# Extra Pool-queue waits after loop waits, and a spacer write on the Vector engine in the chunk sums of a two-layer MetaFormer kernel

A Trainium2 kernel in raw Bass, reviewed for correctness before it was run.

## The reference

~~~python
import numpy as np
import jax
import jax.numpy as jnp
def _softmax(x, axis=-1):
    return jax.nn.softmax(x, axis=axis)
def _gelu(x):
    return jax.nn.gelu(x, approximate=True)
def _silu(x):
    return jax.nn.silu(x)
def _sigmoid(x):
    return jax.nn.sigmoid(x)
def _layernorm(x, axis=-1, eps=1e-05):
    m = jnp.mean(x, axis=axis, keepdims=True)
    v = jnp.var(x, axis=axis, keepdims=True)
    return (x - m) / jnp.sqrt(v + eps)
def _scatter_add(tgt, idx, src, axis=0):
    return tgt.at[idx].add(src)
def _segment_sum(src, seg, n):
    return jax.ops.segment_sum(src, seg, n)
kernel_name = 'mk_metaformer_d2_conv_nchw512_r4_33ca97'
def setup_inputs(seed: int=0):
    np.random.seed(seed)
    _w = jnp.asarray
    def _rec_inputs():
        import jax
        import jax.numpy as jnp
        _gk = jax.random.key(seed)
        x = 7.22e-05 + 1 * jax.random.normal(jax.random.fold_in(_gk, 1), (16, 128, 32, 32), jnp.float32)
        return x
    x = _rec_inputs()
    def _L0_conv_setup():
        import jax, jax.numpy as jnp
        import numpy as np
        H = W = 32
        C = 128
        RED = 16
        def make_gus(v=1.5):
            idx = np.arange(H, dtype=np.float64)
            d2 = (idx[:, None] - idx[None, :]) ** 2
            g1 = np.exp(-d2 / (2.0 * v * v))
            g = np.einsum('ix,ky->ikxy', g1, g1) / (2.0 * np.pi * v * v)
            g = g / g.sum(axis=(2, 3), keepdims=True)
            return jnp.asarray(g.reshape(H * W, H, W), dtype=jnp.float32)
        def _patches3(img, h, w):
            ps = [img[:, :, dy:dy + h, dx:dx + w] for dy in range(3) for dx in range(3)]
            return jnp.stack(ps, axis=-1)
        key = jax.random.key(seed)
        ks = jax.random.split(key, 6)
        b = 16
        return {'x': jax.random.normal(ks[0], (b, C, H, W), dtype=jnp.float32), 'se_w1': jax.random.normal(ks[1], (C // RED, C), dtype=jnp.float32) * 0.02, 'se_b1': jnp.zeros((C // RED,), dtype=jnp.float32), 'se_w2': jax.random.normal(ks[2], (C, C // RED), dtype=jnp.float32) * 0.02, 'se_b2': jnp.zeros((C,), dtype=jnp.float32), 'down_w': jax.random.normal(ks[3], (C, 2 * C), dtype=jnp.float32) * 0.02, 'gus': make_gus(1.5)}
    _L0_conv_all = _L0_conv_setup()
    _L0_conv_in = {k: v for k, v in _L0_conv_all.items() if k in ('se_w1', 'se_b1', 'se_w2', 'se_b2', 'down_w', 'gus')}
    del _L0_conv_all
    def _L0_ffn_setup():
        import jax, jax.numpy as jnp
        import numpy as np
        NUM_EXPERTS = 8
        TOP_K = 2
        key = jax.random.key(seed)
        ks = jax.random.split(key, 6)
        B, S, D, F, E = (2, 512, 128, 384, NUM_EXPERTS)
        scale = 0.02
        return {'x': jax.random.normal(ks[0], (B, S, D), dtype=jnp.float32), 'Wg': jax.random.normal(ks[1], (D, E), dtype=jnp.float32) * scale, 'W1': jax.random.normal(ks[2], (E, D, F), dtype=jnp.float32) * scale, 'W2': jax.random.normal(ks[3], (E, F, D), dtype=jnp.float32) * scale, 'W3': jax.random.normal(ks[4], (E, D, F), dtype=jnp.float32) * scale, 'b3': jax.random.normal(ks[5], (E, F), dtype=jnp.float32) * scale}
    _L0_ffn_all = _L0_ffn_setup()
    _L0_ffn_in = {k: v for k, v in _L0_ffn_all.items() if k in ('Wg', 'W1', 'W2', 'W3', 'b3')}
    del _L0_ffn_all
    def _L1_conv_setup():
        import jax, jax.numpy as jnp
        import numpy as np
        from jax import lax
        DW_HASH_CH = 1337
        DW_HASH_KH = 7919
        DW_HASH_KW = 2971
        DW_HASH_LAYER = 104729
        SIGN_HASH_A = 4099
        SIGN_HASH_B = 6151
        SIGN_HASH_C = 14887
        CHANNELS = 128
        KH, KW = (7, 7)
        CODEBOOK_SIZE = 1024
        LAYER_ID = 3
        STRIDE = (1, 1)
        PADDING = ((3, 3), (3, 3))
        def _hash_tables():
            ch = np.arange(CHANNELS).reshape(CHANNELS, 1, 1)
            kh = np.arange(KH).reshape(1, KH, 1)
            kw = np.arange(KW).reshape(1, 1, KW)
            idx = (ch * DW_HASH_CH + kh * DW_HASH_KH + kw * DW_HASH_KW + LAYER_ID * DW_HASH_LAYER) % CODEBOOK_SIZE
            bits = (ch * SIGN_HASH_A + kh * SIGN_HASH_B + kw * SIGN_HASH_C + LAYER_ID * (SIGN_HASH_A + 29)) % 2
            signs = bits.astype(np.float32) * 2.0 - 1.0
            return (jnp.asarray(idx), jnp.asarray(signs))
        _IDX, _SIGNS = _hash_tables()
        key = jax.random.key(seed)
        k1, k2 = jax.random.split(key)
        x = jax.random.normal(k1, (16, CHANNELS, 24, 24), dtype=jnp.float32)
        codebook = jax.random.normal(k2, (CODEBOOK_SIZE,), dtype=jnp.float32) * 0.01
        bias = jnp.zeros((CHANNELS,), dtype=jnp.float32)
        return {'x': x, 'codebook': codebook, 'bias': bias}
    _L1_conv_all = _L1_conv_setup()
    _L1_conv_in = {k: v for k, v in _L1_conv_all.items() if k in ('codebook', 'bias')}
    del _L1_conv_all
    def _L1_ffn_setup():
        import jax, jax.numpy as jnp
        import numpy as np
        import math
        B, T, D = (4, 2048, 128)
        E, K, F = (8, 2, 512)
        CAP_FACTOR = 1.25
        key = jax.random.key(seed)
        ks = jax.random.split(key, 4)
        return {'x': jax.random.normal(ks[0], (B, T, D), jnp.float32), 'gate_w': jax.random.normal(ks[1], (E, D), jnp.float32) * 0.01, 'w1': jax.random.normal(ks[2], (E, D, F), jnp.float32) * (1.0 / np.sqrt(D)), 'b1': jnp.zeros((E, F), jnp.float32), 'w2': jax.random.normal(ks[3], (E, F, D), jnp.float32) * (1.0 / np.sqrt(F)), 'b2': jnp.zeros((E, D), jnp.float32)}
    _L1_ffn_all = _L1_ffn_setup()
    _L1_ffn_in = {k: v for k, v in _L1_ffn_all.items() if k in ('gate_w', 'w1', 'b1', 'w2', 'b2')}
    del _L1_ffn_all
    return {'x': x, 'L0_conv_se_w1': _L0_conv_in['se_w1'], 'L0_conv_se_b1': _L0_conv_in['se_b1'], 'L0_conv_se_w2': _L0_conv_in['se_w2'], 'L0_conv_se_b2': _L0_conv_in['se_b2'], 'L0_conv_down_w': _L0_conv_in['down_w'], 'L0_conv_gus': _L0_conv_in['gus'], 'L0_ffn_Wg': _L0_ffn_in['Wg'], 'L0_ffn_W1': _L0_ffn_in['W1'], 'L0_ffn_W2': _L0_ffn_in['W2'], 'L0_ffn_W3': _L0_ffn_in['W3'], 'L0_ffn_b3': _L0_ffn_in['b3'], 'L1_conv_codebook': _L1_conv_in['codebook'], 'L1_conv_bias': _L1_conv_in['bias'], 'L1_ffn_gate_w': _L1_ffn_in['gate_w'], 'L1_ffn_w1': _L1_ffn_in['w1'], 'L1_ffn_b1': _L1_ffn_in['b1'], 'L1_ffn_w2': _L1_ffn_in['w2'], 'L1_ffn_b2': _L1_ffn_in['b2']}
def reference(x, L0_conv_se_w1, L0_conv_se_b1, L0_conv_se_w2, L0_conv_se_b2, L0_conv_down_w, L0_conv_gus, L0_ffn_Wg, L0_ffn_W1, L0_ffn_W2, L0_ffn_W3, L0_ffn_b3, L1_conv_codebook, L1_conv_bias, L1_ffn_gate_w, L1_ffn_w1, L1_ffn_b1, L1_ffn_w2, L1_ffn_b2):
    import jax
    import jax.numpy as jnp
    def _L0_conv_ref(x, se_w1, se_b1, se_w2, se_b2, down_w, gus):
        import jax, jax.numpy as jnp
        import numpy as np
        H = W = 32
        C = 128
        RED = 16
        def make_gus(v=1.5):
            idx = np.arange(H, dtype=np.float64)
            d2 = (idx[:, None] - idx[None, :]) ** 2
            g1 = np.exp(-d2 / (2.0 * v * v))
            g = np.einsum('ix,ky->ikxy', g1, g1) / (2.0 * np.pi * v * v)
            g = g / g.sum(axis=(2, 3), keepdims=True)
            return jnp.asarray(g.reshape(H * W, H, W), dtype=jnp.float32)
        def _patches3(img, h, w):
            ps = [img[:, :, dy:dy + h, dx:dx + w] for dy in range(3) for dx in range(3)]
            return jnp.stack(ps, axis=-1)
        b, c, h, w = x.shape
        s = x.mean(axis=(2, 3))
        y = jax.nn.relu(s @ se_w1.T + se_b1)
        y = jax.nn.sigmoid(y @ se_w2.T + se_b2)
        out32 = x * y[:, :, None, None]
        gus_out = jnp.einsum('pyx,bcyx->bpc', gus, out32).reshape(b, c, h, w)
        sig = jax.nn.sigmoid(out32)
        sigp = _patches3(jnp.pad(sig, ((0, 0), (0, 0), (1, 1), (1, 1))), h, w)
        ffp = _patches3(jnp.pad(out32, ((0, 0), (0, 0), (1, 1), (1, 1))), h, w)
        logits = jnp.einsum('bcyx,bcyxk->byxk', sig, sigp) / c
        attn = jax.nn.softmax(logits, axis=-1)
        g2 = jnp.einsum('byxk,bcyxk->byxc', attn, ffp)
        out_csa = g2.reshape(b, c, h, w)
        cat = jnp.concatenate([gus_out, out_csa], axis=1)
        z = jnp.einsum('oi,biyx->boyx', down_w, cat)
        mu = z.mean(axis=(2, 3), keepdims=True)
        var = z.var(axis=(2, 3), keepdims=True)
        zn = (z - mu) * jax.lax.rsqrt(var + 1e-05)
        return jnp.where(zn >= 0, zn, 0.2 * zn)
    def _L0_ffn_ref(x, Wg, W1, W2, W3, b3):
        import jax, jax.numpy as jnp
        import numpy as np
        NUM_EXPERTS = 8
        TOP_K = 2
        logits = jnp.einsum('bsd,de->bse', x, Wg)
        top_logits, top_idx = jax.lax.top_k(logits, TOP_K)
        top_w = jax.nn.softmax(top_logits, axis=-1)
        onehot = jax.nn.one_hot(top_idx, NUM_EXPERTS, dtype=x.dtype)
        C = jnp.sum(onehot * top_w[..., None], axis=-2)
        h = jnp.einsum('bsd,edf->bsef', x, W1)
        g = jnp.einsum('bsd,edf->bsef', x, W3) + b3
        act = jax.nn.silu(h) * g
        out = jnp.einsum('bse,bsef,efd->bsd', C, act, W2)
        return out
    def _L1_conv_ref(x, codebook, bias):
        import jax, jax.numpy as jnp
        import numpy as np
        from jax import lax
        DW_HASH_CH = 1337
        DW_HASH_KH = 7919
        DW_HASH_KW = 2971
        DW_HASH_LAYER = 104729
        SIGN_HASH_A = 4099
        SIGN_HASH_B = 6151
        SIGN_HASH_C = 14887
        CHANNELS = 128
        KH, KW = (7, 7)
        CODEBOOK_SIZE = 1024
        LAYER_ID = 3
        STRIDE = (1, 1)
        PADDING = ((3, 3), (3, 3))
        def _hash_tables():
            ch = np.arange(CHANNELS).reshape(CHANNELS, 1, 1)
            kh = np.arange(KH).reshape(1, KH, 1)
            kw = np.arange(KW).reshape(1, 1, KW)
            idx = (ch * DW_HASH_CH + kh * DW_HASH_KH + kw * DW_HASH_KW + LAYER_ID * DW_HASH_LAYER) % CODEBOOK_SIZE
            bits = (ch * SIGN_HASH_A + kh * SIGN_HASH_B + kw * SIGN_HASH_C + LAYER_ID * (SIGN_HASH_A + 29)) % 2
            signs = bits.astype(np.float32) * 2.0 - 1.0
            return (jnp.asarray(idx), jnp.asarray(signs))
        _IDX, _SIGNS = _hash_tables()
        weight = codebook[_IDX] * _SIGNS.astype(codebook.dtype)
        weight = weight[:, None, :, :]
        out = lax.conv_general_dilated(x, weight, window_strides=STRIDE, padding=PADDING, dimension_numbers=('NCHW', 'OIHW', 'NCHW'), feature_group_count=CHANNELS)
        return out + bias[None, :, None, None]
    def _L1_ffn_ref(x, gate_w, w1, b1, w2, b2):
        import jax, jax.numpy as jnp
        import numpy as np
        import math
        B, T, D = (4, 2048, 128)
        E, K, F = (8, 2, 512)
        CAP_FACTOR = 1.25
        Bx, Tx, Dx = x.shape
        N = Bx * Tx
        C = math.ceil(CAP_FACTOR * N / E)
        xf = x.reshape(N, Dx)
        probs = jax.nn.softmax(xf @ gate_w.T, axis=-1)
        topk_vals, topk_idx = jax.lax.top_k(probs, K)
        topk_vals = topk_vals / topk_vals.sum(-1, keepdims=True)
        flat_e = topk_idx.reshape(N * K)
        onehot = jax.nn.one_hot(flat_e, E, dtype=jnp.int32)
        pos = jnp.cumsum(onehot, axis=0)[jnp.arange(N * K), flat_e] - 1
        keep = pos < C
        pos_safe = jnp.where(keep, pos, C)
        token_ids = jnp.repeat(jnp.arange(N), K)
        buf = jnp.zeros((E, C + 1, Dx), x.dtype).at[flat_e, pos_safe].set(xf[token_ids])
        expert_in = buf[:, :C]
        h = jax.nn.gelu(jnp.einsum('ecd,edf->ecf', expert_in, w1) + b1[:, None, :], approximate=False)
        expert_out = jnp.einsum('ecf,efd->ecd', h, w2) + b2[:, None, :]
        gathered = expert_out[flat_e, jnp.minimum(pos_safe, C - 1)]
        w = (topk_vals.reshape(N * K) * keep).astype(x.dtype)
        out = (gathered * w[:, None]).reshape(N, K, Dx).sum(axis=1)
        return out.reshape(Bx, Tx, Dx)
    def _gn(v, G=32, eps=1e-05):
        B_, C_, H_, W_ = v.shape
        g = v.reshape(B_, G, C_ // G, H_, W_)
        m = jnp.mean(g, axis=(2, 3, 4), keepdims=True)
        s = jnp.var(g, axis=(2, 3, 4), keepdims=True)
        return ((g - m) / jnp.sqrt(s + eps)).reshape(v.shape)
    def _ln_c(v, eps=1e-06):
        m = jnp.mean(v, axis=1, keepdims=True)
        s = jnp.var(v, axis=1, keepdims=True)
        return (v - m) / jnp.sqrt(s + eps)
    def _ln_t(v, eps=1e-05):
        m = jnp.mean(v, axis=-1, keepdims=True)
        s = jnp.var(v, axis=-1, keepdims=True)
        return (v - m) / jnp.sqrt(s + eps)
    def _to_tokens(v):
        B_, C_, H_, W_ = v.shape
        return v.reshape(B_, C_, H_ * W_).transpose(0, 2, 1)
    def _from_tokens(t, like):
        B_, C_, H_, W_ = like.shape
        return t.transpose(0, 2, 1).reshape(B_, C_, H_, W_)
    x = x + _L0_conv_ref(_ln_c(x), L0_conv_se_w1, L0_conv_se_b1, L0_conv_se_w2, L0_conv_se_b2, L0_conv_down_w, L0_conv_gus)
    t = _to_tokens(x)
    t = t + _L0_ffn_ref(_ln_t(t), L0_ffn_Wg, L0_ffn_W1, L0_ffn_W2, L0_ffn_W3, L0_ffn_b3)
    x = _from_tokens(t, x)
    x = x + _L1_conv_ref(_ln_c(x), L1_conv_codebook, L1_conv_bias)
    t = _to_tokens(x)
    t = t + _L1_ffn_ref(_ln_t(t), L1_ffn_gate_w, L1_ffn_w1, L1_ffn_b1, L1_ffn_w2, L1_ffn_b2)
    x = _from_tokens(t, x)
    return x
_drawn_inputs = setup_inputs
def setup_inputs(seed=0):
    import zlib
    import numpy as np
    out = dict(_drawn_inputs(seed))
    spreads = {'L0_conv_se_b1': (0.0, 0.8),
     'L0_conv_se_b2': (0.0, 0.1),
     'L1_conv_bias': (0.0, 0.1),
     'L1_ffn_b1': (0.0, 0.27),
     'L1_ffn_b2': (0.0, 0.1)}
    factors = {'L0_conv_se_w1': 24.281, 'L0_conv_se_w2': 7.394, 'L0_ffn_b3': 20.64}
    for name, (base, spread) in spreads.items():
        noise = np.random.default_rng([zlib.crc32(name.encode()), seed]).standard_normal(out[name].shape)
        drawn = base * np.exp(spread * noise) if base else spread * noise
        out[name] = jnp.asarray(drawn.astype(out[name].dtype))
    for name, factor in factors.items():
        out[name] = (out[name] * factor).astype(out[name].dtype)
    return out
~~~

## The kernel before

This version passed the check below.

Parts that the change does not touch are left out, as marked.

~~~python
from contextlib import ExitStack
import concourse.bass as bass
from concourse import mybir
F32 = mybir.dt.float32
I32 = mybir.dt.int32
U32 = mybir.dt.uint32
ALU = mybir.AluOpType
ACT = mybir.ActivationFunctionType
AX_X = mybir.AxisListType.X
P = 128
class Order:
    def __init__(self, eng, sem, visit, per):
        self.eng, self.sem, self.base, self.per, self.k = eng, sem, visit * per, per, 0
    def step(self, ins):
        ins.then_inc(self.sem, 1)
        self.k += 1
    def settle(self):
        self.eng.wait_ge(self.sem, self.base + self.k)
    def link(self, ins):
        self.step(ins)
        self.settle()
    def end(self):
        assert self.k == self.per, (self.sem, self.k, self.per)
RSQRT_LINKS = 10
# ... lines 25 to 49 left out
STAT_LINKS = 7
# ... lines 51 to 59 left out
B, C, HW = 16, 128, 1024
IMG = 32
NBLK = B * HW // P
KB = HW // P
PAIRS = B // 2
E8 = 8
WIN = 6 * IMG
XS_W = 132
HALO = HW + 2 * IMG
GROUPS = 2
GB = NBLK // GROUPS
F0 = 384
FC0 = F0 // P
RING = 4
TILES0 = -(-(2 * GB + E8 - 1) // RING) * RING
F1 = 512
FC1 = F1 // P
CAP = -(-5 * B * HW // (4 * E8))
CT = CAP // P
assert CT * P == CAP
QT = 4
ROW_W = 132
NOWHERE = 1 << 20
TOKENS = B * HW
KER = 7
CODES = 1024
CG = 8
NCG = C // CG
EDGE = KER // 2
DX = 2 * IMG - 1
def code_place(kh, kw):
    inverse = pow(1337 % CODES, -1, CODES)
    return (kh * 7919 + kw * 2971 + 3 * 104729) * inverse % CODES
def metaformer(nc, x, se_w1, se_b1, se_w2, se_b2, down_w, gus, moe_wg, moe_w1, moe_w2, moe_w3, moe_b3,
               codebook, conv_bias, gate_w, ffn_w1, ffn_b1, ffn_w2, ffn_b2, out):
    hid = se_w1.shape[0]
    with ExitStack() as ctx:
        sems = {}
        def sem(name):
            if name not in sems:
                sems[name] = ctx.enter_context(nc.semaphore(name))
            return sems[name]
        WORDS = 53200
        arena = Arena(ctx.enter_context(nc.sbuf_tensor("arena", [P, WORDS], F32)), WORDS)
        tp = [ctx.enter_context(nc.psum_tensor(f"tp{i}", [P, 1024], F32)) for i in range(2)]
        zp = [ctx.enter_context(nc.psum_tensor(f"zp{i}", [P, 512], F32)) for i in range(2)]
        gp = [ctx.enter_context(nc.psum_tensor(f"gp{i}", [P, 512], F32)) for i in range(2)]
        xt = arena.take(NBLK, P)
        ident = arena.take(P)
        ones = arena.take(P)
        upper = arena.take(P)
        logits = arena.take(NBLK, E8)
        ln_mean = arena.take(NBLK)
        ln_rstd = arena.take(NBLK)
        ln_var = arena.take(16)
        rs_int = arena.take(16)
        rs_tmp = arena.take(16)
        moe_wg_s = arena.take(E8)
        gate_s = arena.take(E8)
        prefer = arena.take(E8)
        cap_base = arena.take(E8)
        carry = arena.take(E8)
        taken = arena.take(E8)
        n_tiles = arena.take(E8)
        first_slot = arena.take(E8)
        tile_no = arena.take(TILES0)
        tile_expert = [arena.take(TILES0) for _ in range(GROUPS)]
        slot = arena.take(2, NBLK)
        weight = arena.take(2, NBLK)
        row_id = arena.take(2, NBLK)
        fill = arena.take(ROW_W)
        piece = arena.take(4, ROW_W)
        piece_slot = arena.take(4)
        top = arena.take(4, GB)
        e_hot = arena.take(2, GB, E8)
        e_tmp = arena.take(3, GB, E8)
        phase = arena.at
        wg = arena.take(8, KB, P)
        w2t = arena.take(P)
        mask = arena.take(6, IMG)
        npad = arena.take(KB)
        w1t_se = arena.take(hid)
        w2t_se = arena.take(P)
        b1_se = arena.take(1)
        b2_se = arena.take(1)
        hidden = arena.take(2)
        xsum = arena.take(2)
        gatey = arena.take(2)
# ... lines 148 to 206 left out
        def scratch(name, *shape):
            return nc.dram_tensor(name, shape, F32, kind="Internal").ap()
# ... lines 209 to 222 left out
        block = ctx.enter_context(nc.Block())
        def pipeline(eng, visit, route=None, aside=None):
            visit(0, 0, True, False, False)
            if aside is not None:
                aside(0)
            visit(1, 1, True, True, False)
            if aside is not None:
                aside(1)
            with eng.Fori(1, 3) as turn:
                visit(2 * turn, 0, True, True, True)
                visit(2 * turn + 1, 1, True, True, True)
            if route is not None:
                route(0)
            visit(6, 0, True, True, True)
            visit(7, 1, True, True, True)
            visit(PAIRS, 0, False, True, True)
            visit(PAIRS + 1, 1, False, False, True)
            if route is not None:
                route(1)
        @block.sync
        def _(sp):
# ... lines 244 to 253 left out
            def aside(n):
                if n == 0:
                    sp.wait_ge(sem("pool_const"), 1)
                    sp.dma_start(by_dist.rearrange("g y x c -> (g y x c)").rearrange("(p a w) -> p a w", p=P, a=KER),
                                 fill[:, 0:DX].rearrange("p (a w) -> p a w", a=1).to_broadcast([P, KER, DX])
# ... lines 259 to 276 left out
            def fill_slots(m, first, rows):
                sp.dma_start(slots[m].rearrange("(p r) w -> p r w", p=P)[:, bass.ds(first, rows), :],
                             fill.rearrange("p (a w) -> p a w", a=1).to_broadcast([P, rows, ROW_W])
                             ).then_inc(sem(f"fill_out{m}"), 16)
            def visit(i, s, front, mid, back):
                if front and not (isinstance(i, int) and i == 0):
                    sp.wait_ge(sem("f1_done"), 2 * i)
                    sp.dma_start(xc, x[bass.ds(2 * i, 2)].rearrange("b c p -> c b p")).then_inc(sem("x_in"), 16)
                if back:
                    for b in range(2):
                        if not (isinstance(i, int) and i == 2 and b == 0):
                            sp.wait_ge(sem("x1_ready"), 2 * (i - 2) + b)
                        if b == 0 and not (isinstance(i, int) and i == 2):
                            sp.wait_ge(sem("lg_done"), 2 * (i - 2))
                        sp.dma_start(xr, x[bass.ds(2 * (i - 2) + b, 1)].rearrange("b c p -> c (b p)")
# ... lines 292 to 298 left out
                if back:
                    m = int(isinstance(i, int))
                    fill_slots(m, (i - 2 - 4 * m) * (TILES0 // 4), TILES0 // 4)
            pipeline(sp, visit, aside=aside)
            sp.wait_ge(sem("z_ready"), 8 * PAIRS)
            sp.wait_ge(sem("lg_ready"), PAIRS)
# ... lines 305 to 349 left out
            def load_results(turn, dst, used, name):
                for u in range(2):
                    if not (isinstance(turn, int) and turn == 0):
                        sp.wait_ge(sem(used), 2 * turn + u - 1)
                    sp.dma_start(dst[u].rearrange("p k s c -> p k (s c)"), by_token[:, bass.ds(4 * (2 * turn + u), 4), :]
# ... lines 355 to 359 left out
                load_toep(g)
            sp.wait_ge(sem("x3_ready"), C // 4)
            def load_expert(e, s):
                for dst, src in ((fw1[s], ffn_w1[bass.ds(e, 1)].rearrange("e d f -> d (e f)")),
                                 (fw2[s], ffn_w2[bass.ds(e, 1)].rearrange("e (c f) d -> f (e c) d", f=P)),
                                 (fb1[s], ffn_b1[bass.ds(e, 1)].rearrange("e (c f) -> f (e c)", f=P)),
                                 (fb2[s], ffn_b2[bass.ds(e, 1)].partition_broadcast(P))):
                    sp.dma_start(dst, src, allow_slow_non_contiguous=True).then_inc(sem(f"expert_in{s}"), 16)
            load_expert(0, 0)
            load_expert(1, 1)
            for q in range(4):
                sp.wait_ge(sem(f"piece_out{q}"), 16 * (GB // 2) * 4)
            per = CT // QT
            def load_quads(pair, s):
                for m in range(per):
                    sp.wait_ge(sem(f"yq_out{m}"), 64 * (2 * pair + s))
                    sp.dma_start(quad_in[m], slots[2][bass.ds((2 * per * pair + per * s + m) * QT * P, QT * P), :]
                                 .rearrange("(q p) w -> p q w", p=P)).then_inc(sem(f"quad_in{m}"), 16)
            load_quads(0, 0)
            load_quads(0, 1)
            with sp.Fori(1, E8 // 2) as pair:
                for s in range(2):
                    sp.wait_ge(sem("yq_ready"), per * (2 * pair - 1 + s))
                    load_expert(2 * pair + s, s)
                    load_quads(pair, s)
            for m in range(per):
                sp.wait_ge(sem(f"yq_out{m}"), 64 * E8)
            load_results(0, y_fin, "fin_ready", "yf_in")
            with sp.Fori(1, NBLK // 8) as turn:
                load_results(turn, y_fin, "fin_ready", "yf_in")
        @block.gpsimd
        def _(pool):
            g = nc.gpsimd
            n = [0]
            def link(ins):
                n[0] += 1
                ins.then_inc(sem("pool_own"), 1)
                pool.wait_ge(sem("pool_own"), n[0])
            g.memset(ident, 0.0)
            g.memset(ones, 1.0)
            g.memset(fill, 0.0)
            g.memset(carry, 0.0)
            link(g.memset(piece.rearrange("p a b -> p (a b)"), 0.0))
            link(g.iota(code_idx.bitcast(I32), pattern=[[P * 1337 % CODES, 8]], base=0, channel_multiplier=1337 % CODES))
            g.iota(fill[:, P:P + 1].bitcast(I32), pattern=[[0, 1]], base=NOWHERE, channel_multiplier=0)
            for k in range(2):
                g.iota(row_id[:, k, :].bitcast(I32), pattern=[[2 * P, NBLK]], base=k, channel_multiplier=2)
            exact = dict(allow_small_or_imprecise_dtypes=True)
            g.iota(prefer, pattern=[[-1, E8]], base=E8, channel_multiplier=0, **exact)
            g.iota(cap_base, pattern=[[CAP, E8]], base=0, channel_multiplier=0, **exact)
            g.iota(tile_no, pattern=[[1, TILES0]], base=0, channel_multiplier=0, **exact)
            link(g.iota(tap_sign.bitcast(I32), pattern=[[1, P]], base=0, channel_multiplier=1))
            g.memset(t32[:, 6:7], 0.0).then_inc(sem("iotas"), 1)
            g.memset(mask.rearrange("p a b -> p (a b)"), 0.0)
            g.memset(npad, 3.0)
            for s in range(2):
                g.memset(xs[s][:, :, :, P:P + 1], 1.0)
            g.memset(sig[:, :, 0:IMG], 0.0)
            link(g.memset(sig[:, :, HALO - IMG:HALO], 0.0))
            link(g.affine_select(out=ident, in_=ident, compare_op=ALU.not_equal, fill=1.0, base=0,
                                 pattern=[[-1, P]], channel_multiplier=1))
            link(g.affine_select(out=upper, in_=ones, compare_op=ALU.is_gt, fill=0.0, base=0,
                                 pattern=[[1, P]], channel_multiplier=-1))
            for y in range(4):
                band = mask[IMG * y:IMG * y + IMG, y:y + 3, :]
                one = ones[IMG * y:IMG * y + IMG, 0:96].rearrange("p (a b) -> p a b", a=3)
                link(g.affine_select(out=band, in_=one, compare_op=ALU.is_ge, fill=0.0, base=1,
                                     pattern=[[0, 3], [-1, IMG]], channel_multiplier=1))
                link(g.affine_select(out=band, in_=band, compare_op=ALU.is_ge, fill=0.0, base=1,
                                     pattern=[[0, 3], [1, IMG]], channel_multiplier=-1))
            g.memset(npad[0:IMG, 0:1], 2.0)
            link(g.memset(npad[P - IMG:P, KB - 1:KB], 2.0))
            link(g.iota(t32[:, 0:1].bitcast(I32), pattern=[[0, 1]], base=0, channel_multiplier=1))
            g.memset(t32[:, 4:5], 0.0).then_inc(sem("pool_const"), 1)
            pool.wait_ge(sem("code_idx"), 1)
            for a in range(CODES // P):
                g.indirect_dma_start(code_val[:, a:a + 1], None, codebook.rearrange("(n a) -> n a", a=1),
                                     bass.IndirectOffsetOnAxis(ap=code_idx[:, a:a + 1].bitcast(U32), axis=0),
                                     bounds_check=CODES - 1, oob_is_err=False).then_inc(sem("codes_in"), 16)
            def send(r, q, turn):
                g.indirect_dma_start(slots[min(r, 2)], bass.IndirectOffsetOnAxis(ap=piece_slot[:, q:q + 1].bitcast(U32), axis=0),
                                     piece[:, q, :], None, bounds_check=slots[min(r, 2)].shape[0] - 1, oob_is_err=False
                                     ).then_inc(sem(f"piece_out{q}"), 16)
            pool.wait_ge(sem("fill_out0"), 16 * 4)
            pool.wait_ge(sem("dist_out"), 16 * KER)
            pool.wait_ge(sem("slots_ready"), 1)
            with pool.Fori(0, GB // 2) as turn:
                for u in range(2):
                    blk = 2 * turn + u
                    for k in range(2):
                        q = 2 * u + k
                        pool.wait_ge(sem(f"piece_out{q}"), 16 * turn)
                        row = piece[:, q, 0:P]
                        if k == 0:
                            g.tensor_tensor(row, xt[:, bass.ds(blk, 1), :].rearrange("p a c -> p (a c)"),
                                            ln_mean[:, bass.ds(blk, 1)].to_broadcast([P, P]), ALU.subtract
                                            ).then_inc(sem(f"centred{q}"), 1)
                            pool.wait_ge(sem(f"centred{q}"), turn + 1)
                            g.tensor_tensor(row, row, ln_rstd[:, bass.ds(blk, 1)].to_broadcast([P, P]), ALU.mult
                                            ).then_inc(sem(f"row_own{q}"), 1)
                            pool.wait_ge(sem(f"row_own{q}"), turn + 1)
                        else:
                            g.tensor_copy(row, piece[:, q - 1, 0:P])
                        g.tensor_copy(piece[:, q, P:P + 1].bitcast(I32), row_id[:, k, bass.ds(blk, 1)].bitcast(I32))
                        g.tensor_copy(piece_slot[:, q:q + 1].bitcast(I32), slot[:, k, bass.ds(blk, 1)].bitcast(I32)
                                      ).then_inc(sem(f"piece_made{q}"), 1)
                        pool.wait_ge(sem(f"piece_made{q}"), turn + 1)
                        send(0, q, turn)
            def result_out(visit, q):
                pool.wait_ge(sem("y_ready"), RING * visit + q + 1)
                g.indirect_dma_start(results, bass.IndirectOffsetOnAxis(ap=tile_in[q][:, P:P + 1].bitcast(U32), axis=0),
                                     y_tile[q], None, bounds_check=2 * TOKENS - 1, oob_is_err=False
                                     ).then_inc(sem(f"y_out{q}"), 16)
            def piece_out(r, turn, q):
                pool.wait_ge(sem(f"piece_made{q}"), r * (GB // 2) + turn + 1)
                send(r, q, turn)
            turns = TILES0 // RING
            pool.wait_ge(sem("fill_out1"), 16 * 4)
            pool.wait_ge(sem("slots_ready"), 2)
            for s in range(2):
                g.memset(toep[s].rearrange("p a b c -> p (a b c)"), 0.0).then_inc(sem("toep_zero"), 1)
            with pool.Fori(0, GB // 2) as turn:
                for q in range(RING):
                    piece_out(1, turn, q)
                    result_out(turn, q)
            for visit in list(range(GB // 2, turns)):
                for q in range(RING):
                    result_out(visit, q)
            with pool.Fori(turns, 2 * turns) as visit:
                for q in range(RING):
                    result_out(visit, q)
            pool.wait_ge(sem("convb_in"), 16)
            with pool.Fori(0, NBLK // 4) as n:
                pool.wait_ge(sem("xn3_ready"), n + 1)
                part = xt[:, bass.ds(4 * n, 4), :]
                g.tensor_tensor(part, part, conv_b.rearrange("p (a c) -> p a c", a=1).to_broadcast([P, 4, P]), ALU.add
                                ).then_inc(sem("biased"), 1)
            pool.wait_ge(sem("fill_out2"), 16 * (E8 * CT // 5))
            for r in (2, 3):
                with pool.Fori(0, GB // 2) as turn:
                    for q in range(4):
                        piece_out(r, turn, q)
            per = CT // QT
            with pool.Fori(0, E8 // 2) as pair:
                for n in range(2 * per):
                    m, u = n % per, n % 2
                    pool.wait_ge(sem("yq_ready"), 2 * per * pair + n + 1)
                    for q in range(QT):
                        g.indirect_dma_start(results, bass.IndirectOffsetOnAxis(ap=quad_in[m][:, q, P:P + 1].bitcast(U32), axis=0),
                                             y_quad[u][:, q, :], None, bounds_check=2 * TOKENS - 1, oob_is_err=False
                                             ).then_inc(sem(f"yq_out{m}"), 16)
        @block.tensor
        def _(pe):
            t = nc.tensor
            pe.wait_ge(sem("pool_const"), 1)
            pe.wait_ge(sem("const_in"), 16 * 7)
            t.transpose(gp[0][:, 0:P], dw_s[:, 0:P], ident)
            t.transpose(gp[0][:, P:2 * P], dw_s[:, P:2 * P], ident).then_inc(sem("wt_done"), 1)
            pe.wait_ge(sem("w1t_ready"), 1)
            pe.wait_ge(sem("gus_in"), 16)
            for j in range(8):
                dst = tp[j % 2]
                if j >= 2:
                    pe.wait_ge(sem("wg_ready"), j - 1)
                for k in range(KB):
                    m = t.matmul(dst[:, P * k:P * k + P], gus_s[:, j, P * k:P * k + P], w1t, start=True, stop=True)
                m.then_inc(sem("wg_done"), 1)
            pe.wait_ge(sem("wg_ready"), 8)
            def visit(i, s, front, mid, back):
                c = 1 - s
                def product(j):
                    if not mid:
                        return
                    if not (isinstance(i, int) and i == 1 and j < 2):
                        pe.wait_ge(sem("z_ready"), 8 * (i - 1) + j - 1)
                    dst = zp[j % 2][:, 0:2 * P].rearrange("p (b c) -> p b c", b=2)
                    for k in range(KB):
                        t.matmul(dst, wg[:, j, k, :], xs[c][:, :, k, 0:P], start=(k == 0), stop=False)
                    if j == 0:
                        pe.wait_ge(sem("g2r_in"), 256 * i)
                    t.matmul(dst, w2t, g2r[c][:, :, j, :], start=False, stop=True).then_inc(sem("z_done"), 1)
                product(0)
                product(1)
                if isinstance(i, int) and i == 6:
                    ranks(0)
                if front:
                    pe.wait_ge(sem("x_in"), 16 * (i + 1))
                    if not (isinstance(i, int) and i == 0):
                        pe.wait_ge(sem("exp_ready"), 8 * i)
                    for b in range(2):
# ... lines 550 to 552 left out
                if back:
                    for b in range(2):
                        pe.wait_ge(sem("x1_ready"), 2 * (i - 2) + b + 1)
                        if front:
                            pe.wait_ge(sem("xs_out"), 2 * i + b + 1)
                        elif isinstance(i, int):
                            pe.wait_ge(sem("exp_ready"), 8 * PAIRS)
                            if i > PAIRS:
# ... lines 561 to 580 left out
                if front:
                    pe.wait_ge(sem("xnc_ready"), 2 * i + 2)
                    if not (isinstance(i, int) and i == 0):
                        pe.wait_ge(sem("g2_ready"), 8 * i)
                    if isinstance(i, int) and i == 6:
                        pe.wait_ge(sem("ranks_read"), 1)
                    t.matmul(gp[0][0:hid, 0:2], w1t_se, xsum, start=True, stop=True).then_inc(sem("se1_done"), 1)
# ... lines 588 to 600 left out
                if back:
                    for b in range(2):
                        pe.wait_ge(sem("tnc_ready"), 2 * (i - 2) + b + 1)
                        if b == 0 and not (isinstance(i, int) and i <= 2):
                            pe.wait_ge(sem("lg_ready"), i - 2)
                        if not front:
# ... lines 607 to 652 left out
            def ranks(r):
# ... lines 654 to 661 left out
                t.matmul(gp[1][:, :], ones, mask_r, start=True, stop=True).then_inc(sem("ranked"), 1)
            pipeline(pe, visit)
            ranks(1)
            turns = TILES0 // RING
            pe.wait_ge(sem("moe_in"), 64)
            pe.wait_ge(sem("ranks_read"), 2)
            def expert_tiles(g):
                te = tile_expert[g].bitcast(I32)
                def up(turn, q, first=False):
                    T = g * TILES0 + RING * turn + q
# ... lines 672 to 680 left out
                def down_2(n, u):
                    T = g * TILES0 + n
                    e = expert_of[1 - u]
                    pe.wait_ge(sem("act_t_ready"), T + 1)
                    if not (g == 0 and isinstance(n, int) and n == 0):
                        pe.wait_ge(sem("y_ready"), T)
                    for c in range(FC0):
# ... lines 688 to 691 left out
                def turn_tiles(turn, first, last):
                    for q in range(RING):
                        n, u = RING * turn + q, q % 2
                        T = g * TILES0 + n
# ... lines 696 to 810 left out
        def _(act):
            A = nc.scalar.activation
            def visit(i, s, front, mid, back):
                def z_out(j):
                    if mid:
                        act.wait_ge(sem("z_done"), 8 * (i - 1) + j + 1)
                        if j == 0 and not (isinstance(i, int) and i < 3):
                            act.wait_ge(sem("d1_done"), 2 * (i - 2))
                        A(zz[1 - s][:, :, P * j:P * j + P], zp[j % 2][:, 0:2 * P].rearrange("p (b c) -> p b c", b=2),
# ... lines 820 to 825 left out
                if front:
                    for b in range(2):
                        act.wait_ge(sem("f1_done"), 2 * i + b + 1)
                        if b == 0 and not (isinstance(i, int) and i < 2):
                            act.wait_ge(sem("z_done"), 8 * (i - 1))
                        A(xs[s][:, b, :, 0:P], tp[b][:, :].rearrange("p (k c) -> p k c", k=KB), ACT.Copy
# ... lines 832 to 843 left out
                if front:
                    for b in range(2):
                        act.wait_ge(sem("f2_done"), 2 * i + b + 1)
                        if not (isinstance(i, int) and i == 0):
                            act.wait_ge(sem("gram_done"), 8 * i)
                        A(sig[:, b, IMG:IMG + HW], tp[b][:, :], ACT.Copy, accum_out=xsum[:, b:b + 1]
# ... lines 850 to 855 left out
                if back:
                    for b in range(2):
                        act.wait_ge(sem("d3_done"), 2 * (i - 2) + b + 1)
                        if b:
                            act.wait_ge(sem("lg_done"), 2 * (i - 2) + b)
                        elif not (isinstance(i, int) and i <= 2):
                            act.wait_ge(sem("lg_done"), 2 * (i - 2))
                        A(tnc, tp[b][:, :].rearrange("p (k c) -> p k c", k=KB), ACT.Copy).then_inc(sem("tnc_ready"), 1)
# ... lines 864 to 867 left out
                if front:
# ... lines 869 to 875 left out
                    for b in range(2):
                        for kk in range(4):
                            act.wait_ge(sem("gram_done"), 4 * (2 * i + b) + kk + 1)
                            if kk == 0 and b:
                                act.wait_ge(sem("at_done"), 8 * i + 4)
                            elif kk == 0 and not (isinstance(i, int) and i == 0):
                                act.wait_ge(sem("at_done"), 8 * i)
                            src = tp[kk // 2][:, 512 * (kk % 2):512 * (kk % 2) + 512].rearrange("p (a w) -> p a w", a=2)
# ... lines 884 to 889 left out
            def weights(r):
# ... lines 891 to 893 left out
                A(weight[:, 1, part], top[:, 2, :], ACT.Sigmoid, scale=-1.0).then_inc(sem("weighed"), 1)
            pipeline(act, visit, weights)
            turns = TILES0 // RING
            def hidden_out(T, u):
# ... lines 898 to 966 left out
        def _(dve):
# ... lines 968 to 970 left out
            v.tensor_scalar(code_idx.bitcast(I32), code_idx.bitcast(I32), CODES - 1, None, ALU.bitwise_and
                            ).then_inc(sem("code_idx"), 1)
            dve.wait_ge(sem("pool_const"), 1)
            ti = t32[:, 0:1].bitcast(I32)
            cst.link(v.tensor_scalar(ti, ti, IMG - 1, None, ALU.bitwise_and))
# ... lines 976 to 987 left out
            for j in range(8):
                dve.wait_ge(sem("wg_done"), j + 1)
                v.tensor_copy(wg[:, j].rearrange("p k c -> p (k c)"), tp[j % 2][:, :]).then_inc(sem("wg_ready"), 1)
            def visit(i, s, front, mid, back):
                if back:
                    o = Order(dve, sem("dve_zstat"), i - 2, 16)
# ... lines 994 to 1003 left out
                    dve.wait_ge(sem("zvar"), i - 1)
                    if not (isinstance(i, int) and i == 2):
                        dve.wait_ge(sem("zn_ready"), 2 * (i - 2))
                    last = rsqrt(v, o, ln_var[:, 0:2], rs_int[:, 0:2].bitcast(I32), rs_tmp[:, 0:2],
# ... lines 1008 to 1034 left out
                if back:
# ... lines 1036 to 1042 left out
                    for b in range(2):
# ... lines 1044 to 1055 left out
                        if b:
                            dve.wait_ge(sem("d3_done"), 2 * (i - 2) + b)
                        elif not (isinstance(i, int) and i == 2):
                            dve.wait_ge(sem("d3_done"), 2 * (i - 2))
                        for k in range(KB):
# ... lines 1061 to 1069 left out
                if front:
# ... lines 1071 to 1076 left out
                    for b in range(2):
# ... lines 1078 to 1082 left out
                        if b:
                            dve.wait_ge(sem("g2r_in"), 128 * (2 * i + b))
                        elif not (isinstance(i, int) and i == 0):
                            dve.wait_ge(sem("g2r_in"), 256 * i)
                        o = Order(dve, sem("dve_g2"), 2 * i + b, 8)
                        if b or not (isinstance(i, int) and i == 0):
                            dve.wait_ge(sem("g2_ready"), 4 * (2 * i + b))
                        for kk in range(4):
# ... lines 1091 to 1185 left out
            def make_pieces(r, turn, u):
                blk = GB * (r % 2) + 2 * turn + u
                for k in range(2):
# ... lines 1189 to 1193 left out
                    v.tensor_copy(piece_slot[:, q:q + 1].bitcast(I32), slot[:, k, bass.ds(blk, 1)].bitcast(I32)
                                  ).then_inc(sem(f"piece_made{q}"), 1)
            pipeline(dve, visit, route, aside)
            turns = TILES0 // RING
            def y_out_of(g, turn, q):
                T = g * TILES0 + RING * turn + q
# ... lines 1200 to 1202 left out
            def turn_tiles(g, turn, first, last, pieces):
                te = tile_expert[g].bitcast(I32)
                for q in range(RING):
                    n, u = RING * turn + q, q % 2
                    T = g * TILES0 + n
                    e = dve.value_load(te[0:1, bass.ds(n, 1)], min_val=0, max_val=E8 - 1)
                    dve.wait_ge(sem("g_done"), T + 1)
                    if not (g == 0 and first and q < 2):
                        dve.wait_ge(sem("act_ready"), T - 1)
                    v.tensor_tensor(act_g[u], tp[1][:, 512 * u:512 * u + F0], b3_s[:, bass.ds(e * F0, F0)], ALU.add
                                    ).then_inc(sem("g_biased"), 1)
                    dve.wait_ge(sem("g_biased"), T + 1)
                    dve.wait_ge(sem("silu_ready"), T + 1)
                    v.tensor_tensor(act_h[u], act_h[u], act_g[u], ALU.mult).then_inc(sem("act_ready"), 1)
                    if not (first and q == 0):
                        y_out_of(g, turn if q else turn - 1, (q - 1) % RING)
                    if pieces and q % 2:
                        make_pieces(1, turn, q // 2)
                if last:
                    y_out_of(g, turn, q)
            turn_tiles(0, 0, True, False, True)
            with dve.Fori(1, GB // 2) as turn:
                turn_tiles(0, turn, False, False, True)
            for turn in range(GB // 2, turns):
                turn_tiles(0, turn, False, turn == turns - 1, False)
            turn_tiles(1, 0, True, False, False)
            with dve.Fori(1, turns - 1) as turn:
                turn_tiles(1, turn, False, False, False)
            turn_tiles(1, turns - 1, False, True, False)
            KC = KB // 2
            flat = lambda z: z.rearrange("p a c -> p (a c)")
            def chunk_sum(turn, u):
                n = 2 * turn + u
                o = Order(dve, sem("dve_sum"), n, 3 + STAT_LINKS + RSQRT_LINKS)
                dve.wait_ge(sem(f"y_in{u}"), 16 * (turn + 1))
                for k in range(KC):
                    at = xt[:, bass.ds(KC * n + k, 1), :]
                    last = v.scalar_tensor_tensor(out=flat(at), in0=y_in[u][:, k, 0, :], scalar=weight[:, 0, bass.ds(KC * n + k, 1)],
                                                  in1=flat(at), op0=ALU.mult, op1=ALU.add)
                o.link(last)
                for k in range(KC):
                    at = xt[:, bass.ds(KC * n + k, 1), :]
                    last = v.scalar_tensor_tensor(out=flat(at), in0=y_in[u][:, k, 1, :], scalar=weight[:, 1, bass.ds(KC * n + k, 1)],
                                                  in1=flat(at), op0=ALU.mult, op1=ALU.add)
                last.then_inc(sem("x2_ready"), 1)
                dve.wait_ge(sem("x2_ready"), n + 1)
                for k in range(KC):
                    last = v.bn_stats(st_c[:, k, :], xt[:, bass.ds(KC * n + k, 1), :])
                o.link(last)
                if not (isinstance(turn, int) and turn == 0):
                    dve.wait_ge(sem("xn3_ready"), n - 1)
                token_stats(v, o, st_c, mean_c[u], var_c[:, 0:KC], rst_c[:, 0:KC], 1e-6, KC)
                last = rsqrt(v, o, var_c[:, 0:KC], rsi_c[:, 0:KC].bitcast(I32), rst_c[:, 0:KC],
                             lambda t, y: v.scalar_tensor_tensor(out=rstd_c[u], in0=t, scalar=1.5, in1=y,
                                                                 op0=ALU.add, op1=ALU.mult))
                o.link(last)
                v.scalar_tensor_tensor(out=mean_c[u], in0=mean_c[u], scalar=-1.0, in1=rstd_c[u], op0=ALU.mult, op1=ALU.mult
                                       ).then_inc(sem("stats3"), 1)
                o.end()
            dve.wait_ge(sem("weighed"), 2)
            for u in range(2):
                chunk_sum(0, u)
            with dve.Fori(1, NBLK // 8) as turn:
                for u in range(2):
                    chunk_sum(turn, u)
            dve.wait_ge(sem("biased"), NBLK // 4)
            with dve.Fori(0, NCG // 4) as turn:
                for n in range(8):
                    at = xt[:, :, bass.ds(32 * turn + 4 * n, 4)]
                    dve.wait_ge(sem("conv_done"), 8 * turn + n + 1)
                    v.tensor_tensor(at, at, banks[n].rearrange("p (c k) -> p k c", c=4), ALU.add).then_inc(sem("x3_ready"), 1)
            dve.wait_ge(sem("x3_ready"), C // 4)
            def take_logits(n, u):
                dve.wait_ge(sem("lg4_done"), n + 1)
                v.tensor_copy(logits[:, bass.ds(KB * n, KB), :], zp[u][:, 0:KB * E8].rearrange("p (k e) -> p k e", e=E8)
                              ).then_inc(sem("lg4_ready"), 1)
            def router(turn, u):
                n = 2 * turn + u
                o = Order(dve, sem("dve_router"), n, 1 + STAT_LINKS + RSQRT_LINKS)
                for k in range(KB):
                    last = v.bn_stats(st_r[:, k, :], xt[:, bass.ds(KB * n + k, 1), :])
                o.link(last)
                token_stats(v, o, st_r, ln_mean[:, bass.ds(KB * n, KB)], var_r, rst_r, 1e-5, KB)
                last = rsqrt(v, o, var_r, rsi_r.bitcast(I32), rst_r,
                             lambda t, y: v.scalar_tensor_tensor(out=ln_rstd[:, bass.ds(KB * n, KB)], in0=t,
                                                                 scalar=1.5, in1=y, op0=ALU.add, op1=ALU.mult))
                last.then_inc(sem("rstd_r"), 1)
                dve.wait_ge(sem("rstd_r"), n + 1)
                if not (isinstance(turn, int) and turn == 0):
                    dve.wait_ge(sem("tn4_done"), n - 1)
                for k in range(KB):
# ... lines 1294 to 1296 left out
                last.then_inc(sem("tn4_ready"), 1)
                if not (isinstance(turn, int) and turn == 0 and u == 0):
                    take_logits(n - 1, 1 - u)
                o.end()
# ... lines 1301 to 1320 left out
            def final_sum(turn, u):
                n = 2 * turn + u
                o = Order(dve, sem("dve_final"), n, 1)
                dve.wait_ge(sem(f"yf_in{u}"), 16 * (turn + 1))
                if not (isinstance(turn, int) and turn == 0):
                    dve.wait_ge(sem("fin_t_done"), n - 1)
                for k in range(KC):
# ... lines 1328 to 1342 left out
_INS = ['x', 'L0_conv_se_w1', 'L0_conv_se_b1', 'L0_conv_se_w2', 'L0_conv_se_b2', 'L0_conv_down_w', 'L0_conv_gus',
        'L0_ffn_Wg', 'L0_ffn_W1', 'L0_ffn_W2', 'L0_ffn_W3', 'L0_ffn_b3', 'L1_conv_codebook', 'L1_conv_bias',
        'L1_ffn_gate_w', 'L1_ffn_w1', 'L1_ffn_b1', 'L1_ffn_w2', 'L1_ffn_b2']
def kernel(**inputs):
# ... lines 1347 to 1353 left out
    for name in _INS:
# ... lines 1355 to 1357 left out
        args.append(nc.dram_tensor(f"in_{name}", a.shape, _mybir.dt.from_np(a.dtype), kind="ExternalInput").ap())
    args.append(nc.dram_tensor("out", (B, C, HW), F32, kind="ExternalOutput").ap())
# ... lines 1360 to 1363 left out
~~~

## The change

The change adds scheduling padding without touching the arithmetic. On the Pool queue a helper `hold()` repeats a wait on the constants semaphore after the loop waits that precede indirect DMAs and elementwise work. On the Vector engine a small memset of a new two-word `idle` tile sits between the wait on `x2_ready` and the `bn_stats` reads of the freshly summed tokens. All tensors, loop bounds and semaphore counts stay as they were.

~~~diff
--- before.py
+++ after.py
@@ -104,8 +104,9 @@
         tp = [ctx.enter_context(nc.psum_tensor(f"tp{i}", [P, 1024], F32)) for i in range(2)]
         zp = [ctx.enter_context(nc.psum_tensor(f"zp{i}", [P, 512], F32)) for i in range(2)]
         gp = [ctx.enter_context(nc.psum_tensor(f"gp{i}", [P, 512], F32)) for i in range(2)]
         xt = arena.take(NBLK, P)
+        idle = arena.take(2)
         ident = arena.take(P)
         ones = arena.take(P)
         upper = arena.take(P)
         logits = arena.take(NBLK, E8)
@@ -395,8 +396,9 @@
                 n[0] += 1
                 ins.then_inc(sem("pool_own"), 1)
                 pool.wait_ge(sem("pool_own"), n[0])
             g.memset(ident, 0.0)
+            g.memset(idle, 0.0)
             g.memset(ones, 1.0)
             g.memset(fill, 0.0)
             g.memset(carry, 0.0)
             link(g.memset(piece.rearrange("p a b -> p (a b)"), 0.0))
@@ -435,8 +437,10 @@
             for a in range(CODES // P):
                 g.indirect_dma_start(code_val[:, a:a + 1], None, codebook.rearrange("(n a) -> n a", a=1),
                                      bass.IndirectOffsetOnAxis(ap=code_idx[:, a:a + 1].bitcast(U32), axis=0),
                                      bounds_check=CODES - 1, oob_is_err=False).then_inc(sem("codes_in"), 16)
+            def hold():
+                pool.wait_ge(sem("pool_const"), 1)
             def send(r, q, turn):
                 g.indirect_dma_start(slots[min(r, 2)], bass.IndirectOffsetOnAxis(ap=piece_slot[:, q:q + 1].bitcast(U32), axis=0),
                                      piece[:, q, :], None, bounds_check=slots[min(r, 2)].shape[0] - 1, oob_is_err=False
                                      ).then_inc(sem(f"piece_out{q}"), 16)
@@ -448,8 +452,9 @@
                     blk = 2 * turn + u
                     for k in range(2):
                         q = 2 * u + k
                         pool.wait_ge(sem(f"piece_out{q}"), 16 * turn)
+                        hold()
                         row = piece[:, q, 0:P]
                         if k == 0:
                             g.tensor_tensor(row, xt[:, bass.ds(blk, 1), :].rearrange("p a c -> p (a c)"),
                                             ln_mean[:, bass.ds(blk, 1)].to_broadcast([P, P]), ALU.subtract
@@ -463,16 +468,20 @@
                         g.tensor_copy(piece[:, q, P:P + 1].bitcast(I32), row_id[:, k, bass.ds(blk, 1)].bitcast(I32))
                         g.tensor_copy(piece_slot[:, q:q + 1].bitcast(I32), slot[:, k, bass.ds(blk, 1)].bitcast(I32)
                                       ).then_inc(sem(f"piece_made{q}"), 1)
                         pool.wait_ge(sem(f"piece_made{q}"), turn + 1)
+                        hold()
                         send(0, q, turn)
             def result_out(visit, q):
                 pool.wait_ge(sem("y_ready"), RING * visit + q + 1)
+                if not isinstance(visit, int):
+                    hold()
                 g.indirect_dma_start(results, bass.IndirectOffsetOnAxis(ap=tile_in[q][:, P:P + 1].bitcast(U32), axis=0),
                                      y_tile[q], None, bounds_check=2 * TOKENS - 1, oob_is_err=False
                                      ).then_inc(sem(f"y_out{q}"), 16)
             def piece_out(r, turn, q):
                 pool.wait_ge(sem(f"piece_made{q}"), r * (GB // 2) + turn + 1)
+                hold()
                 send(r, q, turn)
             turns = TILES0 // RING
             pool.wait_ge(sem("fill_out1"), 16 * 4)
             pool.wait_ge(sem("slots_ready"), 2)
@@ -490,8 +499,9 @@
                     result_out(visit, q)
             pool.wait_ge(sem("convb_in"), 16)
             with pool.Fori(0, NBLK // 4) as n:
                 pool.wait_ge(sem("xn3_ready"), n + 1)
+                hold()
                 part = xt[:, bass.ds(4 * n, 4), :]
                 g.tensor_tensor(part, part, conv_b.rearrange("p (a c) -> p a c", a=1).to_broadcast([P, 4, P]), ALU.add
                                 ).then_inc(sem("biased"), 1)
             pool.wait_ge(sem("fill_out2"), 16 * (E8 * CT // 5))
@@ -503,8 +513,9 @@
             with pool.Fori(0, E8 // 2) as pair:
                 for n in range(2 * per):
                     m, u = n % per, n % 2
                     pool.wait_ge(sem("yq_ready"), 2 * per * pair + n + 1)
+                    hold()
                     for q in range(QT):
                         g.indirect_dma_start(results, bass.IndirectOffsetOnAxis(ap=quad_in[m][:, q, P:P + 1].bitcast(U32), axis=0),
                                              y_quad[u][:, q, :], None, bounds_check=2 * TOKENS - 1, oob_is_err=False
                                              ).then_inc(sem(f"yq_out{m}"), 16)
@@ -1245,8 +1256,9 @@
                     last = v.scalar_tensor_tensor(out=flat(at), in0=y_in[u][:, k, 1, :], scalar=weight[:, 1, bass.ds(KC * n + k, 1)],
                                                   in1=flat(at), op0=ALU.mult, op1=ALU.add)
                 last.then_inc(sem("x2_ready"), 1)
                 dve.wait_ge(sem("x2_ready"), n + 1)
+                v.memset(idle[:, 0:1], 0.0)
                 for k in range(KC):
                     last = v.bn_stats(st_c[:, k, :], xt[:, bass.ds(KC * n + k, 1), :])
                 o.link(last)
                 if not (isinstance(turn, int) and turn == 0):
~~~

## The check

The check is the build for the chip, then a run in the instruction-level simulator with its race detector on. The run must end, and the outputs must be finite and agree with the reference within bounds. The ways it can end:

A. it passes
B. a data race: two accesses to the same memory (SBUF, PSUM or DRAM) that nothing orders, a PSUM bank conflict among them
C. a semaphore race: a wait that different increments can meet, or an increment or clear that is not ordered with a wait and can change what the wait sees
D. deadlock or hang: instructions wait on each other for ever, whether the build finds the cycle, the simulator stops, or the run times out
E. NaN or inf turns up in an output or on the way
F. wrong values: finite, but they differ from the reference by more than the check allows
G. a read of memory that was never written or still holds another tile's data, or an access out of bounds
H. the build refuses the kernel: no space, an operand or instruction that the hardware rules do not allow, or a check of the builder such as low-precision accumulation
I. the chip stops the program with an error

## The review, before the run

**`hold()`, hang and semaphore race.** It waits `pool_const >= 1`. In the code shown, the only increment is Pool's own `g.memset(t32[:, 4:5], 0.0).then_inc(sem("pool_const"), 1)`. That instruction stands before every loop holding a `hold()`. Nothing shown clears or lowers the semaphore, so the wait is met on every trip once that memset has finished. `sp`, `pe` and `dve` already wait on the same value, so one more waiter makes no count ambiguous. A constant threshold inside a `Fori` is right here, because the semaphore never has to advance.

**No new cycle.** `hold()` depends only on earlier Pool work. It comes after an existing wait and before an existing instruction, and removes no wait. In `result_out` it is skipped for Python-integer visits. Those unrolled calls keep `pool.wait_ge(sem("y_ready"), RING * visit + q + 1)`, so they are ordered as before.

**Counts.** No `then_inc` is added or removed.
- `piece_out{q}`, `piece_made{q}`, `y_out{q}`, `yq_out{m}` and `biased` keep their totals.
- The new `g.memset(idle, 0.0)` does not go through `link`, so `n[0]` and `pool_own` still agree.
- The new `v.memset` does not go through `Order`. `chunk_sum` still makes `3 + STAT_LINKS + RSQRT_LINKS` steps and `o.end()` holds.

**`idle`, two engines.** Pool writes both words among its first memsets, and Vector rewrites word 0 in each `chunk_sum`. Pool's write precedes the linked memset of `piece` and the later increment of `pool_const`. Vector executes `dve.wait_ge(sem("pool_const"), 1)` long before the sums. `ident`, `ones`, `fill` and `carry` are initialised in the same unsemaphored way in the passing version. Nothing reads `idle`, so it cannot affect a value.

**`idle`, Vector against itself.** There are NBLK/4 = 32 chunk sums, so word 0 is written 32 times. After each write come the `bn_stats` and `o.link(last)`, which waits for a later Vector instruction to complete. The kernel already relies on that in-order completion: four `bn_stats` carry one increment on the last, and `token_stats` reads all four results. Two successive memsets are therefore ordered.

**`x2_ready` to `bn_stats`.** The wait still stands before the memset, so the reads of `xt` remain ordered after all the weighted adds. The spacer does not replace the semaphore. The Trainium skill's VectorE page says that either a semaphore or one intervening op removes a stale same-engine read; here both are present.

**Layout.** `idle` is taken right after `xt` and before `phase = arena.at`, so no phased buffer overlays it. Every later tile moves by 8 bytes, which keeps 4-byte alignment. The phase base moves with them, so overlays keep their relative positions.

**Space, the least trusted place.** The persistent tiles sum to 22816 words before `phase`, and to 22818 now. That leaves 30382 of `WORDS = 53200` for the largest phase. The convolution phase is large: `wg` alone is 8192 words, and the double-buffered image tiles add many thousands. Several phase allocations are not shown, so the exact peak cannot be checked. A refusal needs the old peak to lie within two words of the limit, which is unlikely.

**Shapes, names, engines.** `idle[:, 0:1]` is a [128, 1] fp32 SBUF operand, legal for a Vector memset. `hold` is defined before the functions that call it and uses only `pool`. The loop variable `n` that shadows the counter list does not matter, because `hold` does not use it. No PSUM access changes.

**Numerics and uninitialised reads.** No operand of any computation changed, and no new read was added.

Chances: A 93%, B 1.5%, C 1%, D 0.5%, E 0.3%, F 0.7%, G 0.5%, H 2%, I 0.5%.

Forecast: A

## The result

The version passed the check.

## An earlier try

An earlier version of this change failed with a data race:

~~~text
RaceCondition: Single-core race (core 0)
WRITE(arena) without proper synchronization with prior op WRITE(arena) which is Pool instruction #54, but this WRITE is only synchronized with Pool instructions through #53.
Prior Instruction I-1134 :  PL TensorTensor wait:S[piece_made0]>=R[Pool_tmp_1108] out=[dt.float32@arena_set+16385:[[53200, 128], [1, 1]]] in=[dt.float32@arena_set+16514:[[53200, 128], [1, 1]], dt.float32@arena_set+16514:[[53200, 128], [1, 1]]] op=AluOpType.mult 
Current Instruction I-1139 :  PL TensorTensor wait:S[piece_out1]>=R[Pool_tmp_1089] out=[dt.float32@arena_set+16385:[[53200, 128], [1, 1]]] in=[dt.float32@arena_set+16514:[[53200, 128], [1, 1]], dt.float32@arena_set+16514:[[53200, 128], [1, 1]]] op=AluOpType.mult 
~~~

From that version to this one:

~~~diff
--- before.py
+++ after.py
@@ -433,19 +433,19 @@
             link(g.memset(npad[P - IMG:P, KB - 1:KB], 2.0))
             link(g.iota(t32[:, 0:1].bitcast(I32), pattern=[[0, 1]], base=0, channel_multiplier=1))
             g.memset(t32[:, 4:5], 0.0).then_inc(sem("pool_const"), 1)
             pool.wait_ge(sem("code_idx"), 1)
             for a in range(CODES // P):
                 g.indirect_dma_start(code_val[:, a:a + 1], None, codebook.rearrange("(n a) -> n a", a=1),
                                      bass.IndirectOffsetOnAxis(ap=code_idx[:, a:a + 1].bitcast(U32), axis=0),
                                      bounds_check=CODES - 1, oob_is_err=False).then_inc(sem("codes_in"), 16)
             def hold():
-                g.tensor_tensor(idle[:, 1:2], ones[:, 0:1], ones[:, 0:1], ALU.mult)
+                pool.wait_ge(sem("pool_const"), 1)
             def send(r, q, turn):
                 g.indirect_dma_start(slots[min(r, 2)], bass.IndirectOffsetOnAxis(ap=piece_slot[:, q:q + 1].bitcast(U32), axis=0),
                                      piece[:, q, :], None, bounds_check=slots[min(r, 2)].shape[0] - 1, oob_is_err=False
                                      ).then_inc(sem(f"piece_out{q}"), 16)
             pool.wait_ge(sem("fill_out0"), 16 * 4)
             pool.wait_ge(sem("dist_out"), 16 * KER)
             pool.wait_ge(sem("slots_ready"), 1)
             with pool.Fori(0, GB // 2) as turn:
                 for u in range(2):
~~~

## Which parts matter

Each of these was run through the same check:

- the change without its part at lines 507 to 1249 (from `for q in range(QT):`) of the kernel before: passed the check

## Why

`hold()` was the riskiest part, and the earlier try isolates it, because only its body differs between the two versions. There it was `g.tensor_tensor(idle[:, 1:2], ones[:, 0:1], ones[:, 0:1], ALU.mult)`, an engine write with no `then_inc`. Now it is `pool.wait_ge(sem("pool_const"), 1)`, which writes no memory.

The tool's addresses fit this. `xt` takes 128 × 128 = 16384 words, so `idle[:, 1:2]` is word 16385, the address in both racing instructions. After `idle` (2 words) and `ident` (128), `ones` starts at 16514, the address of both inputs.

The two instructions carry waits on `piece_made0` and `piece_out1`. In code order the first is the `hold()` before `send(0, q, turn)` for `q = 0`. The second is the `hold()` at the top of the next `q`. Between them stand only the send and `pool.wait_ge(sem(f"piece_out{q}"), 16 * turn)` for `q = 1`. The wait on `piece_made0` proves Pool complete up to the `piece_slot` copy, which the tool counts as #53. The helper's write is #54. No later Pool compute instruction had been waited for, so the second write had nothing ordering it after the first. The `hold()` at the top of `q = 0` was better placed: the subtract after it increments `centred0`, and Pool waits for that before the next `hold()`.

In the passing version the wait is satisfied on every trip. In the code shown, `pool_const` is raised once, by `g.memset(t32[:, 4:5], 0.0).then_inc(sem("pool_const"), 1)`, before every loop that calls `hold()`, and nothing shown lowers it. The threshold is a constant, which is right here inside a `Fori` because the semaphore never has to advance. No increment was added or removed, so `piece_made{q}`, `y_out{q}`, `yq_out{m}` and `biased` keep their totals.

The Vector engine still has an unmarked write, `v.memset(idle[:, 0:1], 0.0)`. It runs once per `chunk_sum`, 2 × 16 = 32 times, on the same word. It is safe where it stands because the last `bn_stats` after it is followed by `o.link(last)`, which increments and waits. Completion through that instruction covers the memset, so the next trip's memset is ordered. The same memset placed with no later Vector instruction waited for before its next trip would have the shape that raced on Pool (not run).

The memset also overwrites a word that Pool wrote in `g.memset(idle, 0.0)`. Later linked Pool instructions and the wait on `pool_const` in the Vector queue order the two. The memset follows `dve.wait_ge(sem("x2_ready"), n + 1)`, so the reads of `xt` keep their own semaphore.

`idle` lies before `phase = arena.at`, so no phased buffer overlays it. It costs two words, and the build accepted that.

The change without its part at lines 507 to 1249, that is without the last `hold()` and the Vector memset, also passed. Neither is needed for the check, and neither harms it. The runs do not show what the extra waits and the spacer are worth in time. They also do not show whether other pairs of the earlier `hold()` writes raced, since the report names one pair.

## On a chip

The simulator pass does not show whether the extra waits or the spacer change anything on a chip. The VectorE page reports that one intervening op or a semaphore each removed a stale same-engine read on trn2; here the semaphore already stands in the code, so what the memset adds rests on nothing shown.

## The review in hindsight

The forecast was right. The deciding step was to see that `hold()` "depends only on earlier Pool work" and waits on a level that nothing shown lowers, so that it adds neither memory traffic nor a count.

The closest call was the repeated memset of `idle` word 0. The review closed it by finding a later instruction that is both marked and waited for: "`o.link(last)`, which waits for a later Vector instruction to complete". That same test, applied to the earlier `hold()`, finds the write before `send` with no such compute instruction between it and the next `hold()` write.

The review placed least trust in arena space, with 22816 words counted before `phase`. The phase sizes were not all printed, so it could not be settled by reading; the build settled it. No real flaw shows.

## What to carry to other kernels

When a filler instruction is added that writes a scratch word, treat the word as a real buffer: between one write and the next, find on that engine either an explicit drain, or an increment on completion by the filler itself or by a later compute instruction (not a DMA issued from its queue) and a wait that covers it. A wait on an earlier instruction covers only up to that instruction, so a filler placed just after such a wait is not covered by it. A filler that only repeats a wait on a level already reached and never lowered writes nothing and cannot race on memory.
